# A change to a kernel

A Trainium2 kernel in raw Bass. Each change is traced through the code before it is run; then its result is given, and at the end why.

## The inputs

From the reference program:

~~~python
kernel_name = 'mk_flamingo_gated_d1_seqx_r8_686d32'
~~~

The reference program's inputs, by name, type and shape:

~~~text
x: float32 [16, 56, 256]
ctx_2048: float32 [16, 1500, 256]
mask_BxS2_ik0: int32 [16, 1500]
g_xattn: float32 [1]
g_ffn: float32 [1]
L0_xattn_Wq: float32 [256, 256]
L0_xattn_bq: float32 [256]
L0_xattn_Wk: float32 [256, 256]
L0_xattn_bk: float32 [256]
L0_xattn_Wv: float32 [256, 256]
L0_xattn_bv: float32 [256]
L0_xattn_Wo: float32 [256, 256]
L0_xattn_bo: float32 [256]
L0_xattn_ln_gamma: float32 [256]
L0_xattn_ln_beta: float32 [256]
L0_xattn_residual_scale: float32 []
L0_ffn_router_gate: float32 [8, 256]
L0_ffn_expert_gate_up: float32 [8, 256, 256]
L0_ffn_expert_down: float32 [8, 128, 256]
~~~

## The kernel

This version passes the check below. Parts that the changes do not touch are left out, as marked.

~~~python
from contextlib import ExitStack
import numpy as np
import concourse.bass as bass
from concourse import mybir
F32 = mybir.dt.float32
F32R = mybir.dt.float32r
U8 = mybir.dt.uint8
I32 = mybir.dt.int32
ALU = mybir.AluOpType
ACT = mybir.ActivationFunctionType
AX_X = mybir.AxisListType.X
P = 128
B, S, H = 16, 56, 256
T = 1500
NH, HD = 16, 16
HALVES = H // P
CHUNKS = 6
CT = T // CHUNKS
TT = 125
TPC = CT // TT
NT = T // TT
HH = NH // HALVES
HALF = HH * S
QG = 4
QH = NH // QG
QW = QH * S
ROWS = B * S
PAIRS = B // 2
R2 = 2 * S
RPH = PAIRS // 2
HR = ROWS // 2
GROUPS = 4
SLOTS = NH // GROUPS
ACC = SLOTS * S
NE, FF = 8, 128
EPS_LN = 1e-5
CLIP = 50.0
E_HI, E_LO = float(np.exp(50.0)), float(np.exp(-50.0))
LIM = 10000.0
def flamingo(nc, x_d, ctx_d, mask_d, gx_d, gf_d, wq_d, bq_d, wk_d, bk_d, wv_d, bv_d, wo_d, bo_d,
             gamma_d, beta_d, rs_d, router_d, gate_up_d, down_d, out_d):
    with ExitStack() as ctx:
        def sb(name, shape, dt=F32):
            return ctx.enter_context(nc.sbuf_tensor(name, shape, dt))
        def sem(name):
            return ctx.enter_context(nc.semaphore(name))
        def after(engine, semaphore, count):
            if isinstance(count, int) and count <= 0:
                return
            engine.wait_ge(semaphore, count)
# ... lines 51 to 54 left out
        den_select = sb("den_select", [P, P])
        later_expert = sb("later_expert", [P, NE, NE])
        eps, minus_half, three_halves = (sb(n, [R2, PAIRS]) for n in ("eps", "minus_half", "three_halves"))
        spare, passed = sb("spare", [P, 2]), sb("passed", [P, CHUNKS])
        wk_hi, wk_lo, wv_hi, wv_lo = (sb(n, [P, HALVES, H], F32R) for n in ("wk_hi", "wk_lo", "wv_hi", "wv_lo"))
        wq, wk, wv = (sb(n, [P, HALVES, H]) for n in ("wq", "wk", "wv"))
        wo = sb("wo", [P, SLOTS, H])
        bq, bk = sb("bq", [P, HALVES]), sb("bk", [P // 2, QG])
        bv, bo, gamma, beta = (sb(n, [P, H]) for n in ("bv", "bo", "gamma", "beta"))
        router = sb("router", [P, HALVES, NE])
        gate_up, down = sb("gate_up", [P, NE, HALVES, 2, FF]), sb("down", [P, NE, H])
        gates = sb("gates", [P, 3])
# ... lines 67 to 83 left out
        delta = sb("delta", [R2, H])
# ... lines 85 to 107 left out
        bank = ctx.enter_context(nc.psum_tensor("bank", [P, 8, 512], F32))
        S_BANK = [0, 2]
        K_BANK = [2, 3]
        MISC_BANK = 5
        V_BANK = [4, 6]
        ACC_BANK = 7
        GU_BANK = [0, 2]
        D_BANK = [4, 6]
        acc = bank[:, ACC_BANK, 0:ACC]
        DEN_BANK = 0
        x_in = [sem(f"x_in{n}") for n in range(2)]
        mask_in, bias_in, small_in, late_in = (sem(n) for n in ("mask_in", "bias_in", "small_in", "late_in"))
# ... lines 120 to 122 left out
        ident_ready, consts = sem("ident_ready"), sem("consts")
        w_hi, w_lo = sem("w_hi"), sem("w_lo")
        chunk_high, chunk_low = sem("chunk_high"), sem("chunk_low")
        wo_clear, v_ones = sem("wo_clear"), sem("v_ones")
# ... lines 127 to 144 left out
        epi = sem("epi")
        delta_step, delta_scaled, x_updated = sem("delta_step"), sem("delta_scaled"), sem("x_updated")
# ... lines 147 to 151 left out
        def den_of(n):
            return bank[:, n, 256:256 + ACC]
        def read_code(engine, b):
            value = engine.value_load(code[0:1, bass.ds(b, 1)], min_val=0, max_val=CODE * (B * CHUNKS + 1))
            bits = [(value >> c) & 1 for c in range(CODE_BITS)]
            counts = [value >> CODE_BITS]
            for c in range(CHUNKS):
                counts.append(counts[-1] + bits[c])
            return bits, counts
        def build_qbd(engine, builder, b, parity, n, pair):
            after(engine, batch_mm, b - 1)
            engine.wait_ge(q_placed, 8 * pair + 4 * (n + 1))
            q = q_rep[n][:, :, S * parity:S * (parity + 1)].unsqueeze(2).broadcast_to([P, QG, QH, S])
            mask = head_mask[:].unsqueeze(1).unsqueeze(3).broadcast_to([P, QG, QH, S])
            builder.tensor_tensor(qbd[parity][n][:], q, mask, ALU.mult).then_inc(qbd_ready, 1)
        AHEAD = {0: (), 1: (0,), 2: (), 3: (1,), 4: (2, 3), 5: (4, 5)}
        X_TILES = [(0,), (1, 2), (3, 4), (5, 6), (7,)]
        H_TILES = [(0, 1), (2, 3), (4, 5), (6, 7)]
        def use_x(n):
            return n + 1 if n else 0
        def use_q(pair):
            return 2 * pair + 4 if not isinstance(pair, int) or pair else 1
        def use_o(pair):
            return 2 * pair + 7 if not isinstance(pair, int) or pair < PAIRS - 1 else USE_H[2] + 1
        USE_H = [2 * PAIRS + 4, 2 * PAIRS + 5, 2 * PAIRS + 7, 2 * PAIRS + 9]
        USE_R = [2 * PAIRS + 6, 2 * PAIRS + 10]
        def root_of(pair):
            return pair + 2 if not isinstance(pair, int) or pair < PAIRS - 1 else pair + 3
        H_ROOT = [PAIRS + 1, PAIRS + 3]
        CODE_BITS = 2 * CHUNKS
        CODE = 1 << CODE_BITS
        NEWTON = 7
        Q_STEPS, DELTA_STEPS = 5, 9
        block = ctx.enter_context(nc.Block())
        @block.sync
        def _(sp):
# ... lines 188 to 192 left out
            sp.dma_start(wv[:], wv_d).then_inc(wv_in, 16)
            sp.dma_start(bv[:], bv_d.partition_broadcast(P)).then_inc(bv_in, 16)
            for c in range(CHUNKS):
                sp.dma_start(ctxT[c][:], ctx_d[0, c]).then_inc(ctx_in[c], 16)
            for c in range(CHUNKS):
                sp.dma_start(ctxT[CHUNKS + c][:], ctx_d[1, c]).then_inc(ctx_in[CHUNKS + c], 16)
            sp.wait_ge(wo_clear, 1)
            for j in range(GROUPS):
                sp.dma_start(wo[2 * HD * j:2 * HD * j + HD], wo_d[j]).then_inc(late_in, 16)
            for tile, source in ((bo, bo_d), (gamma, gamma_d), (beta, beta_d)):
                sp.dma_start(tile[:], source.partition_broadcast(P)).then_inc(late_in, 16)
            for tile, source in ((router, router_d), (gate_up, gate_up_d), (down, down_d)):
                sp.dma_start(tile[:], source).then_inc(late_in, 16)
            with sp.Fori(1, PAIRS) as pair:
                for odd in range(2):
# ... lines 208 to 217 left out
        LATE = 16 * (GROUPS + 6)
        @block.gpsimd
        def _(pool):
            pool.dma_start(mask_i[0:TT], mask_d).then_inc(mask_in, 16)
            for tile, source in ((bq, bq_d), (bk, bk_d)):
                pool.dma_start(tile[:], source).then_inc(bias_in, 16)
            nc.gpsimd.memset(ident[:], 0.0).then_inc(ident_ready, 1)
            nc.gpsimd.memset(eps[:], EPS_LN).then_inc(ident_ready, 1)
            nc.gpsimd.memset(minus_half[:], -0.5).then_inc(ident_ready, 1)
            nc.gpsimd.memset(three_halves[:], 1.5).then_inc(ident_ready, 1)
            pool.wait_ge(ident_ready, 4)
            nc.gpsimd.affine_select(out=ident[:], in_=ident[:], compare_op=ALU.not_equal, fill=1.0, base=0,
                                    pattern=[[-1, P]], channel_multiplier=1).then_inc(ident_ready, 1)
            def inverse_root(n, ready, count, var, root):
                w = var.shape[-1]
                v_e, t = var_eps[:, 0:w], newton[:, 0:w]
                pool.wait_ge(ready, count)
                after(pool, newton_step, NEWTON * n)
                steps = [(v_e, var, eps[:, 0:w], ALU.add), (root, v_e, minus_half[:, 0:w], ALU.pow),
                         (t, root, root, ALU.mult), (t, t, v_e, ALU.mult), (t, t, minus_half[:, 0:w], ALU.mult),
                         (t, t, three_halves[:, 0:w], ALU.add), (root, root, t, ALU.mult)]
                for k, (out, in0, in1, op) in enumerate(steps):
                    if k:
                        pool.wait_ge(newton_step, NEWTON * n + k)
                    nc.gpsimd.tensor_tensor(out, in0, in1, op).then_inc(newton_step, 1)
            inverse_root(0, x_moments, 1, moments[:, 0:1, 1], rstd[:, 0:1])
            nc.gpsimd.memset(code_weights[:], 1.0).then_inc(weights_ready, 1)
            w_code, w_own = code_weights[:, 0:B], code_weights[:, B:2 * B]
            pool.wait_ge(weights_ready, 1)
            nc.gpsimd.affine_select(out=w_code, in_=w_code, compare_op=ALU.is_ge, fill=0.0, base=-1,
                                    pattern=[[CHUNKS, B]], channel_multiplier=-1).then_inc(weights_ready, 1)
            pool.wait_ge(weights_ready, 2)
            nc.gpsimd.tensor_scalar(w_code, w_code, float(CODE), None, ALU.mult).then_inc(weights_ready, 1)
            for c in range(CODE_BITS):
                pool.wait_ge(weights_ready, 3 + c)
                nc.gpsimd.affine_select(out=w_code, in_=w_code, compare_op=ALU.not_equal, fill=float(1 << c), base=c,
                                        pattern=[[CHUNKS, B]], channel_multiplier=-1).then_inc(weights_ready, 1)
            pool.wait_ge(weights_ready, 3 + CODE_BITS)
            nc.gpsimd.affine_select(out=w_own, in_=w_own, compare_op=ALU.is_ge, fill=0.0, base=0,
                                    pattern=[[-CHUNKS, B]], channel_multiplier=1).then_inc(weights_ready, 1)
            pool.wait_ge(weights_ready, 4 + CODE_BITS)
            nc.gpsimd.affine_select(out=w_own, in_=w_own, compare_op=ALU.is_ge, fill=0.0, base=CHUNKS - 1,
                                    pattern=[[CHUNKS, B]], channel_multiplier=-1).then_inc(weights_ready, 1)
            nc.gpsimd.memset(head_of[:], 1.0).then_inc(consts, 1)
            pool.wait_ge(consts, 1)
            nc.gpsimd.affine_select(out=head_of[:], in_=head_of[:], compare_op=ALU.is_ge, fill=0.0, base=0,
                                    pattern=[[-HD, HH]], channel_multiplier=1).then_inc(consts, 1)
            pool.wait_ge(consts, 2)
            nc.gpsimd.affine_select(out=head_of[:], in_=head_of[:], compare_op=ALU.is_ge, fill=0.0, base=HD - 1,
                                    pattern=[[HD, HH]], channel_multiplier=-1).then_inc(consts, 1)
            pool.wait_ge(consts, 3)
            nc.gpsimd.tensor_tensor(head_mask[:], head_of[:, 0:QH], head_of[:, QH:HH], ALU.add).then_inc(mask_made, 1)
            inverse_root(1, x_moments, PAIRS, moments[:, 1:PAIRS, 1], rstd[:, 1:PAIRS])
            def delta_of(pair):
                inverse_root(root_of(pair), delta_step, DELTA_STEPS * pair + 8, delta_moments[:, 1:2], delta_rstd[:])
                pool.wait_ge(delta_step, DELTA_STEPS * pair + 9)
                nc.gpsimd.tensor_tensor(delta[:], delta[:], gamma[0:R2], ALU.mult).then_inc(delta_scaled, 1)
                pool.wait_ge(delta_scaled, 2 * pair + 1)
                nc.gpsimd.tensor_tensor(delta[:], delta[:], beta[0:R2], ALU.add).then_inc(delta_scaled, 1)
            for n, source in enumerate((gx_d, gf_d, rs_d)):
                pool.dma_start(gates[:, n:n + 1], source.partition_broadcast(P)).then_inc(small_in, 16)
            nc.gpsimd.memset(den_select[:], 0.0).then_inc(consts, 1)
            nc.gpsimd.memset(later_expert[:], 1.0).then_inc(consts, 1)
            nc.gpsimd.memset(wo[:], 0.0).then_inc(wo_clear, 1)
            pool.wait_ge(consts, 5)
            sel = den_select[:].rearrange("k (j m) -> k j m", j=GROUPS)
            nc.gpsimd.affine_select(out=sel, in_=sel, compare_op=ALU.not_equal, fill=1.0, base=-HD,
                                    pattern=[[-2 * HD, GROUPS], [0, 2 * HD]], channel_multiplier=1).then_inc(consts, 1)
            nc.gpsimd.affine_select(out=later_expert[:], in_=later_expert[:], compare_op=ALU.is_ge, fill=0.0,
                                    base=-1, pattern=[[1, NE], [-1, NE]], channel_multiplier=0).then_inc(consts, 1)
            for n in range(2):
                pool.wait_ge(qbd_ready, 2)
                build_qbd(pool, nc.gpsimd, 1, 1, n, 0)
            pool.wait_ge(late_in, LATE)
            with pool.Fori(0, PAIRS - 1) as pair:
                for n in range(2):
                    build_qbd(pool, nc.gpsimd, 2 * pair + 2, 0, n, pair + 1)
                for n in range(2):
                    build_qbd(pool, nc.gpsimd, 2 * pair + 3, 1, n, pair + 1)
                delta_of(pair)
            LAST = PAIRS - 1
            inverse_root(H_ROOT[0], h_moments, LAST, moments[:, 0:LAST, 1], rstd[:, 0:LAST])
            delta_of(LAST)
            inverse_root(H_ROOT[1], h_moments, PAIRS, moments[:, LAST:PAIRS, 1], rstd[:, LAST:PAIRS])
        CONSTS = 7
        SMALL = 16 * 3
        @block.tensor
        def _(pe):
            def transposes(tiles, use, ready, count):
                pe.wait_ge(ready, count)
                after(pe, misc_out, use)
                w = R2 * len(tiles)
                for k in range(HALVES):
                    for j, t in enumerate(tiles):
                        mm = nc.tensor.transpose(bank[:, MISC_BANK, w * k + R2 * j:w * k + R2 * (j + 1)],
                                                 normed[:, t, P * k:P * (k + 1)], ident[0:R2, 0:R2])
                mm.then_inc(misc_mm, 1)
            def x_transposes(n):
                transposes(X_TILES[n], use_x(n), x_clean, X_TILES[n][-1] + 1)
            def h_transposes(n):
                transposes(H_TILES[n], USE_H[n], h_normal, H_TILES[n][-1] + 1)
            def queries(pair):
                pe.wait_ge(misc_out, use_q(pair))
                for m in range(HALVES):
                    for k in range(HALVES):
                        mm = nc.tensor.matmul(bank[:, MISC_BANK, R2 * m:R2 * (m + 1)], wq[:, k, P * m:P * (m + 1)],
                                              rowsT[:, k, bass.ds(pair * R2, R2)],
                                              start=(k == 0), stop=(k == HALVES - 1))
                mm.then_inc(misc_mm, 1)
            def project_out(pair):
                pe.wait_ge(epi, 6 * pair + 6)
                pe.wait_ge(misc_out, use_o(pair))
                for slot in range(SLOTS):
                    mm = nc.tensor.matmul(bank[0:R2, MISC_BANK, 0:H], ctx_pair[:, slot].rearrange("p b s -> p (b s)"),
                                          wo[:, slot, :], start=(slot == 0), stop=(slot == SLOTS - 1))
                mm.then_inc(misc_mm, 1)
            def route(h):
                pe.wait_ge(misc_out, USE_R[h])
                for t in range(RPH):
                    r0 = HR * h + R2 * t
                    for k in range(HALVES):
                        mm = nc.tensor.matmul(bank[0:R2, MISC_BANK, NE * t:NE * (t + 1)], rowsT[:, k, r0:r0 + R2],
                                              router[:, k, :], start=(k == 0), stop=(k == HALVES - 1))
                mm.then_inc(misc_mm, 1)
            def find_general():
                pe.wait_ge(any_ready, 2)
                nc.tensor.matmul(bank[0:B * CHUNKS, 0, 0:1], chunk_any[0:TT], ones[0:TT], start=True,
                                 stop=True).then_inc(any_mm, 1)
            def encode():
                pe.wait_ge(weights_ready, 5 + CODE_BITS)
                pe.wait_ge(general_ready, 1)
                nc.tensor.matmul(bank[0:1, 1, 0:2 * B], general[:], code_weights[:], start=True,
                                 stop=True).then_inc(code_mm, 1)
            def k_proj(n, g):
                for m in range(HALVES):
                    terms = [(w, t, k) for w, t in ((wk_lo, ctx_hi), (wk_hi, ctx_lo), (wk_hi, ctx_hi))
                             for k in range(HALVES)]
                    for j, (w, t, k) in enumerate(terms):
                        mm = nc.tensor.matmul(bank[:, K_BANK[m], 0:CT], w[:, k, P * m:P * (m + 1)], t[n][:, k, :],
                                              start=(j == 0), stop=(j == len(terms) - 1))
                    mm.then_inc(k_mm, 1)
            def v_proj(n, t):
                t0 = TT * t
                terms = [(x, w, k) for x, w in ((ctx_lo, wv_hi), (ctx_hi, wv_lo), (ctx_hi, wv_hi)) for k in range(HALVES)]
                for j, (x, w, k) in enumerate(terms):
                    mm = nc.tensor.matmul(bank[0:TT, V_BANK[t], 0:H], x[n][:, k, t0:t0 + TT], w[:, k, :],
                                          start=(j == 0), stop=(j == len(terms) - 1))
                mm.then_inc(v_mm, 1)
            def scores(parity, t):
                for g in range(QG):
                    col = QW * (g % 2)
                    for n in range(2):
                        mm = nc.tensor.matmul(bank[0:TT, S_BANK[t] + g // 2, col:col + QW],
                                              k_split[:, g, TT * t:TT * (t + 1)], qbd[parity][n][:, g],
                                              start=(n == 0), stop=(n == 1))
                mm.then_inc(s_mm, 1)
            def p_v(v_rows, p_rows, p_heads, semaphore):
                for slot in range(SLOTS):
                    for j in range(GROUPS):
                        h = GROUPS * slot + j
                        p_cols = p_rows[:, S * h:S * (h + 1)] if p_heads else p_rows
                        mm = nc.tensor.matmul(acc[2 * HD * j:2 * HD * j + HD + 1, S * slot:S * (slot + 1)],
                                              v_rows[:, h, 0:HD + 1], p_cols, start=False, stop=False,
                                              skip_group_check=True)
                mm.then_inc(semaphore, 1)
            def attend_chunk(b, parity, c, g):
                pe.wait_ge(chunk_low, CHUNKS * b + c + 1)
                k_proj(c, g)
# ... lines 386 to 397 left out
            def sum_v_of_masked(b):
                pe.wait_ge(total_ready, b + 1)
                for k in range(HALVES):
                    mm = nc.tensor.matmul(bank[0:1, V_BANK[1], 0:H], ctx_total[:, k:k + 1], wv[:, k, :],
                                          start=(k == 0), stop=(k == HALVES - 1))
                mm.then_inc(v_sum_mm, 1)
            def masked_chunks(b):
                pe.wait_ge(v_masked_out, b + 1)
                p_v(v_masked, p_masked[:], False, batch_mm)
            def denominators(b, den_bank):
                pe.wait_ge(acc_out, b + 1)
                nc.tensor.matmul(den_of(den_bank), den_select[:], acc_sb[:], start=True, stop=True,
                                 skip_group_check=True).then_inc(den_mm, 1)
            def batch(b, parity, work, first=False, last=False):
                bits, g = read_code(pe, b)
                if not first:
                    denominators(b - 1, DEN_BANK)
                nc.tensor.matmul(acc, zero_row[0:1, 0:P], zero_row[:], start=True, stop=False, skip_group_check=True)
                for c in range(CHUNKS):
                    with pe.If(bits[c] > 0):
                        attend_chunk(b, parity, c, g[c])
                    work(c)
                masked_chunks(b)
                if not last:
                    sum_v_of_masked(b + 1)
            def first_work(c):
                for n in {1: (1,), 2: (2,), 3: (3, 4)}.get(c, ()):
                    x_transposes(n)
            def odd_work(pair, c):
                if c == 0:
                    queries(pair + 1)
            def even_work(pair, c):
                if c == 2:
                    project_out(pair)
            def last_work(c):
                if c == 5:
                    h_transposes(0)
                    h_transposes(1)
                    route(0)
                    h_transposes(2)
            find_general()
            pe.wait_ge(ident_ready, 5)
            x_transposes(0)
            pe.wait_ge(wq_in, 16)
            queries(0)
            encode()
            pe.wait_ge(w_hi, 2)
            pe.wait_ge(w_lo, 2)
            pe.wait_ge(consts, CONSTS)
            pe.wait_ge(v_ones, TPC + 3)
            pe.wait_ge(counts_ready, 2)
            sum_v_of_masked(0)
            batch(0, 0, first_work, first=True)
            pe.wait_ge(late_in, LATE)
            with pe.Fori(0, PAIRS - 1) as pair:
# ... lines 453 to 455 left out
            def expert_in(s):
                h, e = s // NE, s % NE
                after(pe, act_out, s - 1)
                for g in range(2):
                    for k in range(HALVES):
                        mm = nc.tensor.matmul(bank[:, GU_BANK[s % 2] + g, 0:HR], gate_up[:, e, k, g, :],
                                              rowsT[:, k, HR * h:HR * (h + 1)],
                                              start=(k == 0), stop=(k == HALVES - 1))
                mm.then_inc(gu_mm, 1)
            def expert_out(s):
                e = s % NE
                pe.wait_ge(act_out, s + 1)
                for n in range(2):
                    after(pe, d_out, RPH * (s - 1) + 2 * (n + 1))
                    for k in range(2):
                        t = 2 * n + k
                        mm = nc.tensor.matmul(bank[0:R2, D_BANK[n], H * k:H * (k + 1)],
                                              act[:, s % 2, R2 * t:R2 * (t + 1)], down[:, e, :], start=True, stop=True)
                    mm.then_inc(d_mm, 1)
# ... lines 475 to 490 left out
        def _(act_e):
            def k_high(g):
                for m in range(HALVES):
                    act_e.wait_ge(k_mm, HALVES * g + m + 1)
                    for a in range(2):
                        n = 2 * m + a
                        nc.scalar.activation(k_split[0:64, n, :], bank[64 * a:64 * (a + 1), K_BANK[m], 0:CT],
                                             ACT.Identity, bias=bk[:, n:n + 1]).then_inc(k_hi, 1)
            def read_chunk(b, turn, parity, c, general, done):
                n = CHUNKS * parity + c
                with act_e.If(general > 0):
                    act_e.wait_ge(ctx_in[n], 16 * turn + 16)
                    act_e.wait_ge(v_mm, 1 + TPC * done)
                    nc.scalar.copy(ctx_hi[c][:], ctxT[n][:]).then_inc(chunk_high, 1)
                with act_e.Else():
                    act_e.wait_ge(ctx_in[n], 16 * turn + 16)
                    after(act_e, total_ready, b)
                    after(act_e, chunk_high, CHUNKS * b + c)
# ... lines 509 to 511 left out
                    ins.then_inc(chunk_high, 1)
            def exps(parity, c, g):
                for t in range(TPC):
                    i = TPC * c + t
                    act_e.wait_ge(s_mm, TPC * g + t + 1)
                    banks = bank[0:TT, S_BANK[t]:S_BANK[t] + HALVES, 0:HALF]
                    nc.scalar.activation(p[t][:].rearrange("t (m n) -> t m n", m=HALVES), banks, ACT.Exp,
                                         bias=mask_bias[0:TT, parity, i:i + 1],
                                         scale=mask_scale[0:TT, parity, i:i + 1]).then_inc(exp_out, 1)
            def copy_transposes(tiles, use):
                act_e.wait_ge(misc_mm, use + 1)
                w = R2 * len(tiles)
                nc.scalar.copy(rowsT[:, :, R2 * tiles[0]:R2 * tiles[0] + w],
                               bank[:, MISC_BANK, 0:HALVES * w].rearrange("p (k n) -> p k n", k=HALVES)
                               ).then_inc(misc_out, 1)
            def q_bias(pair):
                act_e.wait_ge(misc_mm, use_q(pair) + 1)
                for m in range(HALVES):
                    ins = nc.scalar.activation(q_raw[:, m], bank[:, MISC_BANK, R2 * m:R2 * (m + 1)], ACT.Identity,
                                               bias=bq[:, m:m + 1])
                ins.then_inc(misc_out, 1)
            def q_highs(pair):
                act_e.wait_ge(q_step, Q_STEPS * (pair + 1))
                nc.scalar.copy(q_high[:], fix[:, 0:HALVES * R2].rearrange("p (m r) -> p m r", m=HALVES)).then_inc(q_hi, 1)
            def place_queries(pair, n):
                act_e.wait_ge(q_lo, pair + 1)
                after(act_e, qbd_ready, 4 * pair)
                source = q_high[:].bitcast(F32) if n == 0 else q_rest[:]
                for a in range(2):
                    for copy in range(2):
                        out = q_rep[n][64 * copy:64 * (copy + 1)].rearrange("p (m a) r -> p m a r", a=2)[:, :, a]
                        nc.scalar.copy(out, source[64 * a:64 * (a + 1)]).then_inc(q_placed, 1)
            def acc_copy(b):
                act_e.wait_ge(batch_mm, b + 1)
                nc.scalar.copy(acc_sb[:], acc).then_inc(acc_out, 1)
            def den_copy(b, den_bank):
                act_e.wait_ge(den_mm, b + 1)
                nc.scalar.copy(den_sb[:], den_of(den_bank)).then_inc(den_out, 1)
            def batch(b, parity, turn, work, first=False, last=False):
                bits, g = read_code(act_e, b)
                if not first:
                    acc_copy(b - 1)
                    den_copy(b - 1, DEN_BANK)
                for c in range(CHUNKS):
                    with act_e.If(bits[c] > 0):
                        k_high(g[c])
                        act_e.wait_ge(mask_ready, b + 1)
                        exps(parity, c, g[c])
                    for r in () if last else AHEAD[c]:
                        read_chunk(b + 1, turn + parity, 1 - parity, r, bits[CHUNKS + r], g[r + 1])
                    work(c)
            def first_work(c):
                for n in {1: (1,), 2: (2,), 3: (3, 4)}.get(c, ()):
                    copy_transposes(X_TILES[n], use_x(n))
            def odd_work(pair, c):
                if c == 0:
                    q_bias(pair + 1)
                if c == 5:
                    q_highs(pair + 1)
                    place_queries(pair + 1, 0)
                    place_queries(pair + 1, 1)
            def last_work(c):
                if c == 5:
                    for n in range(2):
                        copy_transposes(H_TILES[n], USE_H[n])
                    exps_of_logits(0)
                    copy_transposes(H_TILES[2], USE_H[2])
            def exps_of_logits(h):
                act_e.wait_ge(shifted, h + 1)
                nc.scalar.activation(probs[:, RPH * h:RPH * (h + 1)], logits[:, RPH * h:RPH * (h + 1)],
                                     ACT.Exp).then_inc(e_out, 1)
            copy_transposes(X_TILES[0], use_x(0))
            act_e.wait_ge(bias_in, 32)
            q_bias(0)
            act_e.wait_ge(wk_in, 16)
            nc.scalar.copy(wk_hi[:], wk[:]).then_inc(w_hi, 1)
            act_e.wait_ge(wv_in, 16)
            nc.scalar.copy(wv_hi[:], wv[:]).then_inc(w_hi, 1)
            q_highs(0)
            place_queries(0, 0)
            place_queries(0, 1)
            act_e.wait_ge(counts_ready, 2)
            bits, _ = read_code(act_e, 0)
            for c in range(CHUNKS):
                read_chunk(0, 0, 0, c, bits[c], 0)
            act_e.wait_ge(small_in, SMALL)
            nc.scalar.activation(tanhs[:], gates[:, 0:2], ACT.Tanh).then_inc(tanh_ready, 1)
            batch(0, 0, 0, first_work, first=True)
            with act_e.Fori(0, PAIRS - 1) as pair:
# ... lines 601 to 605 left out
            for s in range(2 * NE):
                act_e.wait_ge(gu_mm, s + 1)
                after(act_e, act_out, s - 1)
                nc.scalar.activation(silu[:, s % 2], bank[:, GU_BANK[s % 2], 0:HR], ACT.Silu).then_inc(silu_out, 1)
# ... lines 610 to 614 left out
        def _(dve):
            count = [0]
            def step(ins):
                count[0] += 1
                ins.then_inc(chain, 1)
                dve.wait_ge(chain, count[0])
            def stand_still(semaphore, count):
                dve.wait_ge(semaphore, count)
                nc.vector.tensor_copy(spare[:, 0:1], spare[:, 1:2])
            def clean(t, f, g, m, semaphore, done, part):
                if part == 0:
                    nc.vector.tensor_scalar(f, t, 0.0, LIM, ALU.max, ALU.min).then_inc(semaphore, 1)
                    nc.vector.tensor_scalar(g, t, 0.0, -LIM, ALU.min, ALU.max).then_inc(semaphore, 1)
                    nc.vector.tensor_scalar(m, t, 0.0, 0.0, ALU.mult, ALU.is_equal).then_inc(semaphore, 1)
                if part == 1:
                    dve.wait_ge(semaphore, done + 2)
                    nc.vector.tensor_tensor(f, f, g, ALU.add).then_inc(semaphore, 1)
                    stand_still(semaphore, done + 4)
                    nc.vector.copy_predicated(f, m, t).then_inc(semaphore, 1)
            def moments_of(tiles, ready):
                for t in tiles:
                    ins = nc.vector.bn_stats(stats[:, t, :], x_sb[:, t])
                step(ins)
                for t in tiles:
                    nc.vector.bn_aggr(moments[:, t, :], stats[:, t, :]).then_inc(ready, 1)
            def normalise_rows(t, root, ready):
                dve.wait_ge(newton_step, NEWTON * (root + 1))
                nc.vector.tensor_scalar(normed[:, t], x_sb[:, t], moments[:, t, 0:1], rstd[:, t:t + 1],
                                        ALU.subtract, ALU.mult).then_inc(ready, 1)
            def rest_of_chunk(b, parity, c, general, done):
                n = CHUNKS * parity + c
                with dve.If(general > 0):
                    dve.wait_ge(chunk_high, CHUNKS * b + c + 1)
                    dve.wait_ge(v_mm, 1 + TPC * done)
                    after(dve, total_ready, b)
                    nc.vector.memset(ctx_sums[:, :, c:c + 1], 0.0).then_inc(sum_step, 1)
                    nc.vector.tensor_tensor(ctx_lo[c][:], ctxT[n][:], ctx_hi[c][:].bitcast(F32),
                                            ALU.subtract).then_inc(chunk_low, 1)
                with dve.Else():
                    nc.vector.tensor_copy(passed[:, c:c + 1], spare[:, 1:2]).then_inc(chunk_low, 1)
            def k_low(g):
                for m in range(HALVES):
                    for a in range(2):
                        n = 2 * m + a
                        dve.wait_ge(k_hi, QG * g + n + 1)
                        nc.vector.scalar_tensor_tensor(k_split[64:128, n, :], bank[64 * a:64 * (a + 1), K_BANK[m], 0:CT],
                                                       bk[:, n:n + 1], k_split[0:64, n, :].bitcast(F32),
                                                       ALU.add, ALU.subtract).then_inc(k_lo, 1)
            def clean_queries(pair, part):
                dve.wait_ge(misc_out, use_q(pair) + 1)
                w = HALVES * R2
                clean(q_raw[:].rearrange("p m r -> p (m r)"), fix[:, 0:w], fix_neg[:, 0:w], finite[:, 0:w],
                      q_step, Q_STEPS * pair, part)
            def low_queries(pair):
                dve.wait_ge(q_hi, pair + 1)
                nc.vector.tensor_tensor(q_rest[:], fix[:, 0:HALVES * R2].rearrange("p (m r) -> p m r", m=HALVES),
                                        q_high[:].bitcast(F32), ALU.subtract).then_inc(q_lo, 1)
            def mask_of(b, parity):
                after(dve, acc_out, b - 1)
                cols = attend[0:TT, bass.ds(b * NT, NT)]
                nc.vector.tensor_scalar(mask_scale[0:TT, parity], cols, HD ** -0.5, None, ALU.mult)
                nc.vector.tensor_scalar(mask_bias[0:TT, parity], cols, 1.0, CLIP, ALU.subtract,
                                        ALU.mult).then_inc(mask_ready, 1)
            def v_copy(g, t):
                dve.wait_ge(v_mm, 1 + TPC * g + t + 1)
                nc.vector.tensor_tensor(v[t][:, :, 0:HD],
                                        bank[0:TT, V_BANK[t], 0:H].rearrange("t (h d) -> t h d", h=NH),
                                        bv[0:TT].rearrange("t (h d) -> t h d", h=NH), ALU.add).then_inc(v_out, 1)
            def p_clip(g, t):
                dve.wait_ge(exp_out, TPC * g + t + 1)
                nc.vector.tensor_scalar(p[t][:], p[t][:], E_HI, E_LO, ALU.min, ALU.max).then_inc(p_out, 1)
            def total_of_masked(b):
                dve.wait_ge(chunk_high, CHUNKS * (b + 1))
                dve.wait_ge(chunk_low, CHUNKS * (b + 1))
                after(dve, v_sum_mm, b)
                nc.vector.tensor_reduce(ctx_total[:], ctx_sums[:], AX_X, ALU.add).then_inc(total_ready, 1)
            def v_of_masked(b):
                dve.wait_ge(v_sum_mm, b + 1)
                rows = masked_rows[0:1, bass.ds(b, 1)]
                after(dve, batch_mm, b)
                nc.vector.tensor_copy(v_masked[0:1, :, HD:HD + 1], rows.unsqueeze(1).broadcast_to([1, NH, 1]))
                nc.vector.tensor_copy(masked_now[:], rows).then_inc(now_step, 1)
                dve.wait_ge(now_step, b + 1)
                nc.vector.scalar_tensor_tensor(v_masked[0:1, :, 0:HD], bv[0:1].rearrange("t (h d) -> t h d", h=NH),
                                               masked_now[:], bank[0:1, V_BANK[1], 0:H].rearrange("t (h d) -> t h d", h=NH),
                                               ALU.mult, ALU.add).then_inc(v_masked_out, 1)
            def normalise(b, parity, part):
                dve.wait_ge(den_out, b + 1)
                if part == 0:
                    nc.vector.scalar_tensor_tensor(inv_den[:], den_sb[:], 1e-8, den_sb[:], ALU.mult,
                                                   ALU.add).then_inc(epi, 1)
                if part == 1:
                    dve.wait_ge(epi, 3 * b + 1)
                    nc.vector.reciprocal(inv_den[:], inv_den[:]).then_inc(epi, 1)
                if part == 2:
                    dve.wait_ge(epi, 3 * b + 2)
                    nc.vector.tensor_tensor(ctx_pair[:, :, parity],
                                            acc_sb[:].rearrange("p (r s) -> p r s", r=SLOTS),
                                            inv_den[:].rearrange("p (r s) -> p r s", r=SLOTS),
                                            ALU.mult).then_inc(epi, 1)
            def delta_clean(pair, part):
                if part == 0:
                    dve.wait_ge(misc_mm, use_o(pair) + 1)
                    nc.vector.tensor_tensor(delta[:], bank[0:R2, MISC_BANK, 0:H], bo[0:R2], ALU.add).then_inc(misc_out, 1)
                    dve.wait_ge(misc_out, use_o(pair) + 1)
                clean(delta[:], fix[0:R2], fix_neg[0:R2], finite[0:R2], delta_step, DELTA_STEPS * pair, part)
            def delta_moments_of(pair):
                done = DELTA_STEPS * pair
                dve.wait_ge(delta_step, done + 5)
                nc.vector.tensor_scalar(delta[:], fix[0:R2], rscale[0:R2], None, ALU.mult).then_inc(delta_step, 1)
                dve.wait_ge(delta_step, done + 6)
                nc.vector.bn_stats(delta_stats[:], delta[:]).then_inc(delta_step, 1)
                stand_still(delta_step, done + 7)
                nc.vector.bn_aggr(delta_moments[:], delta_stats[:]).then_inc(delta_step, 1)
            def delta_normalise(pair):
                dve.wait_ge(newton_step, NEWTON * (root_of(pair) + 1))
                nc.vector.tensor_scalar(delta[:], delta[:], delta_moments[:, 0:1], delta_rstd[:],
                                        ALU.subtract, ALU.mult).then_inc(delta_step, 1)
            def add_delta(pair):
                dve.wait_ge(delta_scaled, 2 * pair + 2)
                x_tile = x_sb[:, bass.ds(pair, 1)].rearrange("p a h -> p (a h)")
                nc.vector.scalar_tensor_tensor(x_tile, delta[:], tanhs[0:R2, 0:1], x_tile,
                                               ALU.mult, ALU.add).then_inc(x_updated, 1)
            def shift_logits(h):
                half = logits[:, RPH * h:RPH * (h + 1)]
                dve.wait_ge(misc_mm, USE_R[h] + 1)
                nc.vector.tensor_copy(half, bank[0:R2, MISC_BANK, 0:RPH * NE].rearrange("p (r e) -> p r e", r=RPH)
                                      ).then_inc(misc_out, 1)
                dve.wait_ge(misc_out, USE_R[h] + 1)
                step(nc.vector.tensor_reduce(row_max[:], half, AX_X, ALU.max))
                nc.vector.tensor_tensor(half, half, row_max[:].unsqueeze(2).broadcast_to([R2, RPH, NE]),
                                        ALU.subtract).then_inc(shifted, 1)
            def expert_ranks(h):
                by_row = [R2, RPH, NE]
                pr, wt = probs[:, RPH * h:RPH * (h + 1)], weight[:, RPH * h:RPH * (h + 1)]
                dve.wait_ge(e_out, h + 1)
                step(nc.vector.tensor_reduce(row_sum[:], pr, AX_X, ALU.add))
                step(nc.vector.reciprocal(row_inv[:], row_sum[:]))
                step(nc.vector.tensor_tensor(pr, pr, row_inv[:].unsqueeze(2).broadcast_to(by_row), ALU.mult))
                pairs = [R2, RPH, NE, NE]
                mine, other = pr.unsqueeze(3).broadcast_to(pairs), pr.unsqueeze(2).broadcast_to(pairs)
                step(nc.vector.tensor_tensor(above[:], other, mine, ALU.is_gt))
                step(nc.vector.tensor_tensor(ties[:], other, mine, ALU.is_equal))
                step(nc.vector.tensor_tensor(ties[:], ties[:], later_expert[0:R2].unsqueeze(1).broadcast_to(pairs),
                                             ALU.mult))
                step(nc.vector.tensor_tensor(above[:], above[:], ties[:], ALU.add))
            def expert_weights(h):
                by_row = [R2, RPH, NE]
                pr, wt = probs[:, RPH * h:RPH * (h + 1)], weight[:, RPH * h:RPH * (h + 1)]
                step(nc.vector.tensor_reduce(wt, above[:], AX_X, ALU.add))
                step(nc.vector.tensor_scalar(wt, wt, 1.5, None, ALU.is_lt))
                step(nc.vector.tensor_tensor(wt, wt, pr, ALU.mult))
                step(nc.vector.tensor_reduce(row_sum[:], wt, AX_X, ALU.add))
                step(nc.vector.reciprocal(row_inv[:], row_sum[:]))
                step(nc.vector.tensor_tensor(wt, wt, row_inv[:].unsqueeze(2).broadcast_to(by_row), ALU.mult))
            def batch(b, parity, work, first=False, last=False):
                bits, g = read_code(dve, b)
                for c in range(CHUNKS):
                    if c == 0:
                        v_of_masked(b)
                    with dve.If(bits[c] > 0):
                        k_low(g[c])
                        v_copy(g[c], 0)
                        v_copy(g[c], 1)
                        p_clip(g[c], 0)
                        p_clip(g[c], 1)
                    for r in () if last else AHEAD[c]:
                        rest_of_chunk(b + 1, 1 - parity, r, bits[CHUNKS + r], g[r + 1])
                    if c == CHUNKS - 1 and not last:
                        total_of_masked(b + 1)
                    if c == 0 and not last:
                        mask_of(b + 1, 1 - parity)
                    if c == 1 and not first:
                        for part in range(3):
                            normalise(b - 1, 1 - parity, part)
                    work(c)
            def clean_rows(t):
                dve.wait_ge(x_normal, t + 1)
                step(nc.vector.tensor_scalar(fix[0:R2], normed[:, t], 0.0, None, ALU.max))
                nc.vector.scalar_tensor_tensor(normed[:, t], normed[:, t], 0.0, fix[0:R2], ALU.min,
                                               ALU.add).then_inc(x_clean, 1)
            def first_work(c):
                for t in {0: (1, 2), 1: (3, 4), 2: (5, 6, 7)}.get(c, ()):
                    normalise_rows(t, 1, x_normal)
                    clean_rows(t)
            def odd_work(pair, c):
                if c == 4:
                    clean_queries(pair + 1, 0)
                    clean_queries(pair + 1, 1)
                if c == 5:
                    low_queries(pair + 1)
            def even_work(pair, c):
                if c == 3:
                    delta_clean(pair, 0)
                    delta_clean(pair, 1)
                    delta_moments_of(pair)
                if c == 4:
                    delta_normalise(pair)
                if c == 5:
                    add_delta(pair)
            def last_work(c):
                if c in (0, 1):
                    moments_of(range(RPH) if c == 0 else range(RPH, PAIRS - 1), h_moments)
                if c in (4, 5):
                    for t in range(RPH) if c == 4 else range(RPH, PAIRS - 1):
                        normalise_rows(t, H_ROOT[0], h_normal)
                if c == 5:
                    shift_logits(0)
            nc.vector.memset(spare[:], 0.0).then_inc(spare_clear, 1)
            dve.wait_ge(spare_clear, 1)
            nc.vector.memset(ones[:], 1.0).then_inc(any_ready, 1)
            nc.vector.memset(zero_row[:], 0.0).then_inc(v_ones, 1)
            nc.vector.memset(v_masked[:], 0.0).then_inc(v_ones, 1)
            nc.vector.memset(p_masked[:], E_LO).then_inc(v_ones, 1)
            nc.vector.memset(masked_now[:], 0.0).then_inc(v_mm, 1)
            for n in range(TPC):
                nc.vector.memset(v[n][:], 1.0).then_inc(v_ones, 1)
            dve.wait_ge(mask_in, 16)
            step(nc.vector.tensor_copy(attend[0:TT], mask_i[0:TT]))
            step(nc.vector.tensor_scalar(attend[0:TT], attend[0:TT], 0.5, None, ALU.is_gt))
            nc.vector.tensor_reduce(chunk_any[0:TT], attend[0:TT].rearrange("t (n i) -> t n i", i=TPC), AX_X,
                                    ALU.max).then_inc(any_ready, 1)
            dve.wait_ge(any_mm, 1)
            nc.vector.tensor_scalar(general[:], bank[0:B * CHUNKS, 0, 0:1], 0.5, None, ALU.is_gt).then_inc(general_ready, 1)
            dve.wait_ge(x_in[0], 16)
            moments_of((0,), x_moments)
            normalise_rows(0, 0, x_normal)
            clean_rows(0)
            dve.wait_ge(x_in[1], 16)
            moments_of(range(1, PAIRS), x_moments)
            dve.wait_ge(w_hi, 1)
# ... lines 846 to 853 left out
            nc.vector.tensor_scalar(masked_rows[:], code_f[:, B:2 * B], -float(CT), float(T), ALU.mult,
                                    ALU.add).then_inc(counts_ready, 1)
            dve.wait_ge(w_hi, 2)
            nc.vector.tensor_tensor(wv_lo[:], wv[:], wv_hi[:].bitcast(F32), ALU.subtract).then_inc(w_lo, 1)
# ... lines 858 to 860 left out
            mask_of(0, 0)
            dve.wait_ge(small_in, SMALL)
            step(nc.vector.tensor_scalar(rscale[:], gates[:, 2:3], 0.0, 0.3, ALU.max, ALU.min))
            dve.wait_ge(bv_in, 16)
# ... lines 865 to 880 left out
            def gate(s):
                dve.wait_ge(silu_out, s + 1)
                after(dve, d_mm, 2 * (s - 1))
                nc.vector.tensor_tensor(act[:, s % 2], silu[:, s % 2], bank[:, GU_BANK[s % 2] + 1, 0:HR],
                                        ALU.mult).then_inc(act_out, 1)
            def add_expert(s):
                for t in range(RPH):
                    n, r, e = RPH * s + t, RPH * (s // NE) + t, s % NE
                    dve.wait_ge(d_mm, n // 2 + 1)
                    out, share = bank[0:R2, D_BANK[t // 2], H * (t % 2):H * (t % 2 + 1)], weight[:, r, e:e + 1]
                    if e == 0:
                        nc.vector.tensor_scalar(y[:, r], out, share, None, ALU.mult).then_inc(d_out, 1)
                    else:
                        dve.wait_ge(d_out, n - RPH + 1)
                        nc.vector.scalar_tensor_tensor(y[:, r], out, share, y[:, r], ALU.mult, ALU.add).then_inc(d_out, 1)
            def finish(h):
                dve.wait_ge(d_out, ROWS // R2 * NE // 2 * (h + 1))
                half = x_sb[:, RPH * h:RPH * (h + 1)].rearrange("p r h -> p (r h)")
                nc.vector.scalar_tensor_tensor(half, y[:, RPH * h:RPH * (h + 1)].rearrange("p r h -> p (r h)"),
                                               tanhs[0:R2, 1:2], half, ALU.mult, ALU.add).then_inc(y_done, 1)
            gate(0)
            expert_weights(0)
# ... lines 903 to 927 left out
def kernel(x, ctx_2048, mask_BxS2_ik0, g_xattn, g_ffn, L0_xattn_Wq, L0_xattn_bq, L0_xattn_Wk, L0_xattn_bk,
# ... lines 929 to 932 left out
    def rows_by_block(w):
        return np.asarray(w).T.reshape(HALVES, P, -1).transpose(1, 0, 2)
# ... lines 935 to 952 left out
    args = [nc.dram_tensor(k, a.shape, mybir.dt.from_np(a.dtype), kind="ExternalInput").ap() for k, a in arrays.items()]
    args.append(nc.dram_tensor("out_dram", (ROWS, H), F32, kind="ExternalOutput").ap())
# ... lines 955 to 958 left out
~~~

## The check

Each version is built for the chip and then run in the instruction-level simulator with its race detector on. The run must end, and the outputs must be finite and agree with the reference within bounds. A version can fail by a data race, a semaphore race, a deadlock, NaN or inf, wrong values, a read of memory that it has not written, or a refusal by the build. The simulator fills memory that was never written with NaN and refuses most reads of bytes that still belong to an earlier tile.

## Change 1, to the kernel above

~~~diff
--- before.py
+++ after.py
@@ -270,21 +270,6 @@
             inverse_root(1, x_moments, PAIRS, moments[:, 1:PAIRS, 1], rstd[:, 1:PAIRS])
             def delta_of(pair):
                 inverse_root(root_of(pair), delta_step, DELTA_STEPS * pair + 8, delta_moments[:, 1:2], delta_rstd[:])
-                pool.wait_ge(delta_step, DELTA_STEPS * pair + 9)
-                nc.gpsimd.tensor_tensor(delta[:], delta[:], gamma[0:R2], ALU.mult).then_inc(delta_scaled, 1)
-                pool.wait_ge(delta_scaled, 2 * pair + 1)
-                nc.gpsimd.tensor_tensor(delta[:], delta[:], beta[0:R2], ALU.add).then_inc(delta_scaled, 1)
-            for n, source in enumerate((gx_d, gf_d, rs_d)):
-                pool.dma_start(gates[:, n:n + 1], source.partition_broadcast(P)).then_inc(small_in, 16)
-            nc.gpsimd.memset(den_select[:], 0.0).then_inc(consts, 1)
-            nc.gpsimd.memset(later_expert[:], 1.0).then_inc(consts, 1)
-            nc.gpsimd.memset(wo[:], 0.0).then_inc(wo_clear, 1)
-            pool.wait_ge(consts, 5)
-            sel = den_select[:].rearrange("k (j m) -> k j m", j=GROUPS)
-            nc.gpsimd.affine_select(out=sel, in_=sel, compare_op=ALU.not_equal, fill=1.0, base=-HD,
-                                    pattern=[[-2 * HD, GROUPS], [0, 2 * HD]], channel_multiplier=1).then_inc(consts, 1)
-            nc.gpsimd.affine_select(out=later_expert[:], in_=later_expert[:], compare_op=ALU.is_ge, fill=0.0,
-                                    base=-1, pattern=[[1, NE], [-1, NE]], channel_multiplier=0).then_inc(consts, 1)
             for n in range(2):
                 pool.wait_ge(qbd_ready, 2)
                 build_qbd(pool, nc.gpsimd, 1, 1, n, 0)
@@ -325,7 +310,7 @@
                                               start=(k == 0), stop=(k == HALVES - 1))
                 mm.then_inc(misc_mm, 1)
             def project_out(pair):
-                pe.wait_ge(epi, 6 * pair + 6)
+                pe.wait_ge(epi, 6 * pair + 7)
                 pe.wait_ge(misc_out, use_o(pair))
                 for slot in range(SLOTS):
                     mm = nc.tensor.matmul(bank[0:R2, MISC_BANK, 0:H], ctx_pair[:, slot].rearrange("p b s -> p (b s)"),
@@ -427,7 +412,7 @@
                 if c == 0:
                     queries(pair + 1)
             def even_work(pair, c):
-                if c == 2:
+                if c == 5:
                     project_out(pair)
             def last_work(c):
                 if c == 5:
@@ -543,6 +528,7 @@
                         nc.scalar.copy(out, source[64 * a:64 * (a + 1)]).then_inc(q_placed, 1)
             def acc_copy(b):
                 act_e.wait_ge(batch_mm, b + 1)
+                act_e.wait_ge(epi, 3 * b + 1)
                 nc.scalar.copy(acc_sb[:], acc).then_inc(acc_out, 1)
             def den_copy(b, den_bank):
                 act_e.wait_ge(den_mm, b + 1)
@@ -704,10 +690,10 @@
                     nc.vector.scalar_tensor_tensor(inv_den[:], den_sb[:], 1e-8, den_sb[:], ALU.mult,
                                                    ALU.add).then_inc(epi, 1)
                 if part == 1:
-                    dve.wait_ge(epi, 3 * b + 1)
+                    dve.wait_ge(epi, 3 * b + 2)
                     nc.vector.reciprocal(inv_den[:], inv_den[:]).then_inc(epi, 1)
                 if part == 2:
-                    dve.wait_ge(epi, 3 * b + 2)
+                    dve.wait_ge(epi, 3 * b + 3)
                     nc.vector.tensor_tensor(ctx_pair[:, :, parity],
                                             acc_sb[:].rearrange("p (r s) -> p r s", r=SLOTS),
                                             inv_den[:].rearrange("p (r s) -> p r s", r=SLOTS),
@@ -731,6 +717,10 @@
                 nc.vector.tensor_scalar(delta[:], delta[:], delta_moments[:, 0:1], delta_rstd[:],
                                         ALU.subtract, ALU.mult).then_inc(delta_step, 1)
             def add_delta(pair):
+                dve.wait_ge(delta_step, DELTA_STEPS * pair + 9)
+                nc.vector.tensor_tensor(delta[:], delta[:], gamma[0:R2], ALU.mult).then_inc(delta_scaled, 1)
+                dve.wait_ge(delta_scaled, 2 * pair + 1)
+                nc.vector.tensor_tensor(delta[:], delta[:], beta[0:R2], ALU.add).then_inc(delta_scaled, 1)
                 dve.wait_ge(delta_scaled, 2 * pair + 2)
                 x_tile = x_sb[:, bass.ds(pair, 1)].rearrange("p a h -> p (a h)")
                 nc.vector.scalar_tensor_tensor(x_tile, delta[:], tanhs[0:R2, 0:1], x_tile,
@@ -784,7 +774,7 @@
                         total_of_masked(b + 1)
                     if c == 0 and not last:
                         mask_of(b + 1, 1 - parity)
-                    if c == 1 and not first:
+                    if c == (5 if parity and not last else 1) and not first:
                         for part in range(3):
                             normalise(b - 1, 1 - parity, part)
                     work(c)
@@ -804,16 +794,14 @@
                 if c == 5:
                     low_queries(pair + 1)
             def even_work(pair, c):
-                if c == 3:
+                if c == 5:
                     delta_clean(pair, 0)
                     delta_clean(pair, 1)
                     delta_moments_of(pair)
-                if c == 4:
                     delta_normalise(pair)
-                if c == 5:
                     add_delta(pair)
             def last_work(c):
-                if c in (0, 1):
+                if c in (0, 3):
                     moments_of(range(RPH) if c == 0 else range(RPH, PAIRS - 1), h_moments)
                 if c in (4, 5):
                     for t in range(RPH) if c == 4 else range(RPH, PAIRS - 1):
@@ -824,6 +812,7 @@
             dve.wait_ge(spare_clear, 1)
             nc.vector.memset(ones[:], 1.0).then_inc(any_ready, 1)
             nc.vector.memset(zero_row[:], 0.0).then_inc(v_ones, 1)
+            nc.vector.memset(passed[:], 0.0).then_inc(epi, 1)
             nc.vector.memset(v_masked[:], 0.0).then_inc(v_ones, 1)
             nc.vector.memset(p_masked[:], E_LO).then_inc(v_ones, 1)
             nc.vector.memset(masked_now[:], 0.0).then_inc(v_mm, 1)
~~~

### Trace

**1. The diff in order.**
- Pool, `delta_of`: loses the gamma and beta operations on `delta` (two `delta_scaled` increments) and the `delta_step` wait.
- Pool, same hunk: loses three DMAs into `gates` (`small_in`), memsets of `den_select`, `later_expert` (`consts`) and `wo` (`wo_clear`), the wait `consts >= 5`, and two `affine_select` (`consts`).
- PE `project_out`: wait on `epi` becomes `6 * pair + 7`; its call moves from c == 2 to c == 5.
- ACT `acc_copy`: new wait `epi >= 3 * b + 1`.
- DVE `normalise`: waits rise by one; its place in non-last odd batches becomes c == 5.
- DVE `add_delta`: gains the two operations on `delta`.
- DVE `even_work` gathers at c == 5; `last_work` moves the second `moments_of` to c == 3.
- DVE start: `memset(passed)` increments `epi`.

**2. Does `epi` still count correctly?** The memset gives 1 before any batch. `normalise(0)` part 0 gives 2, part 1 waits for `3*0+2 = 2` and gives 3, part 2 waits for 3 and gives 4. For b = 7, the base is 1 + 21 = 22; part 0 gives 23, part 1 waits for 23, part 2 waits for 24 and gives 25. For b = 15, base 46, the waits are 47 and 48, ending at 49. `project_out(0)` needs `normalise(1)` finished, which is 7, and it waits for 7; pair 7 waits for 49. The shift by one is consistent.

**3. Can the new `acc_copy` wait cycle?** `acc_copy(0)` needs `epi >= 1`, which the early memset gives. `acc_copy(b - 1)`, issued at the start of ACT batch b, needs `3(b-1)+1`, the end of `normalise(b-2)`, which DVE issues in batch b-1, before it enters batch b. With b = 2 that is 4, given by `normalise(0)` at c == 5 of DVE batch 1. That needs `den_out >= 1`, made by ACT at the start of its batch 1. No cycle arises among these printed lines. The wait also keeps `acc_sb` from being overwritten while part 2 still reads it.

**4. Is the new memset of `passed` legal and ordered?** `passed` is [P, CHUNKS] F32 in SBUF, and a memset on the Vector engine is legal there. The printed accesses to it are `tensor_copy` writes in `rest_of_chunk` on the same engine. It is a write followed by writes on that engine, with no printed reader. The Trainium skill, on VectorE's DRAIN, says the next operation does not start until the pipe empties, and warns only that this is no fence for a read after a write; what orders these writes here is DVE's own wait on `chain` in `step`, on an operation issued after the memset and before `rest_of_chunk`.

**5. Do the moved `delta` operations have their operands and order?** `delta_normalise` takes `delta_step` to `9 * pair + 9`. `add_delta` waits for that value, multiplies by `gamma[0:R2]`, waits for `delta_scaled >= 2 * pair + 1`, adds `beta[0:R2]`, and the old line waits for `2 * pair + 2`. For pair 0 the values are 9, 1, 2; for pair 3, 36, 7, 8; for pair 7, 72, 15, 16. The operands are [112, 256] in SBUF, all starting at partition 0. Their data comes from SP under `late_in`; whether DVE waits on that before its first use is in left-out lines. The arithmetic of the semaphores closes, but the source of gamma and beta depends on SP, taken up in step 7.

**6. Who now increments `consts`?** The printed increments left are the memset of `head_of` (1), and its two `affine_select` (2 and 3). The removed block supplied 4 and 5 by the memsets of `den_select` and `later_expert`, and 6 and 7 by the two `affine_select`. `CONSTS = 7` is unchanged, and the passing code's printed increments sum to exactly 7. The PE, before its first batch, still runs `pe.wait_ge(consts, CONSTS)`. The semaphore ends at 3, so PE stops there. Could the block have been moved elsewhere by the diff? The hunk offsets settle it: the first hunk begins at 270 on both sides, the next at 325 against 310, which is exactly the 15 removed lines, and all later offsets are accounted for by the lines seen. No hunk adds the block back, and the unprinted regions are untouched.

**7. Who now increments `wo_clear`?** Its only printed increment was `nc.gpsimd.memset(wo[:], 0.0).then_inc(wo_clear, 1)`. SP runs `sp.wait_ge(wo_clear, 1)` before the `wo`, `bo`, `gamma`, `beta`, `router`, `gate_up` and `down` loads. With the value at 0, SP never issues them, `late_in` stays at 0 against `LATE = 160`, and Pool stops at `pool.wait_ge(late_in, LATE)` if it gets that far. Gamma and beta are therefore never loaded, and equally never read.

**8. Who now increments `small_in`?** The three removed DMAs gave 3 * 16 = 48 = `SMALL`. ACT waits `act_e.wait_ge(small_in, SMALL)` before the tanh and before batch 0. DVE waits for the same value after `mask_of(0, 0)`. Both see 0. Thus four engines, PE, SP, ACT and DVE, each stop at a wait with no printed producer, and Pool follows through `late_in`.

**9. Can another fault be met before the stop?** Would `den_select`, `later_expert`, `wo` or `gates` be read unwritten? `den_select` is read in `denominators`, behind PE's `consts` wait; `gates` is read behind `small_in`; `wo` is read in `project_out`, in batches after that; `later_expert` is read in `expert_ranks`, after DVE's `small_in` wait. All are unreachable. Pool's remaining early lines, `build_qbd(1, 1, n, 0)` after `qbd_ready >= 2`, keep their own waits: `q_placed >= 4` and 8. The removed lines gave them no operand, since `head_mask` is produced after `consts >= 3`, which is still reached.

**10. The other moves, briefly.** `project_out` at c == 5 and `delta_clean` at c == 5 use `misc_mm >= use_o(pair) + 1`, unchanged numbers. Since `odd_work` and `even_work` are called from different batches, the order of the MISC bank uses stays queries then project_out. The loop body calling them is left out, so nothing more is claimed. `moments_of` at c == 3 for tiles 4 to 6 still precedes its root's use at c == 4 and 5: `normalise_rows` waits on `newton_step`, which Pool raises only after `h_moments >= 7`. None of these is reached anyway.

**11. Weighing.** The changed `epi` counts and the moved `delta` work hold as far as printed lines go. The removed Pool block took with it every increment that `wo_clear` and `small_in` had and four of the seven of `consts`, while the waits on 1, 48 and 7 remain. These failures are certain on every schedule and come before the first batch, ahead of any read of the missing data. The forecast is that the engines wait for ever, with the SP wait on `wo_clear` and the PE wait on `consts` among the first never met.

Verdict before the run: it deadlocks (chance of passing: 1 in 100).

### Result

The version deadlocked.

~~~text
DeadlockException: Deadlock detected!
simulate(): machine quiescent with 7 timeline(s) still parked — deadlock:
  The program has branches, so an instruction said to be still to come may never run.
  Core 0: SP is stuck at I-71 (DMACopy, kernel.py:201): wo_clear (Sem130) is 0 and must be >= 1. Nothing found on this core adds to it.
  Core 0: PE is stuck at I-460 (EventSemaphore, just before kernel.py:386): consts (Sem125) is 3 and must be >= 7. Everything found on this core that adds to it has run; PL I-301 (TensorScalarAffineSelect, kernel.py:266) is the last in program order.
  Core 0: ACT is stuck at I-3646 (Activation, kernel.py:584): small_in (Sem104) is 0 and must be >= 48. Nothing found on this core adds to it.
  Core 0: DVE is stuck at I-5373 (TensorScalarPtr, kernel.py:852): small_in (Sem104) is 0 and must be >= 48. Nothing found on this core adds to it.
  Core 0: PL is stuck at I-327 (RegisterMove, just after kernel.py:166): late_in (Sem105) is 0 and must be >= 160. SP I-71 (DMACopy, kernel.py:201) would add 16, but SP is stuck at it; 9 more instructions would add to it.
~~~

## Trying a fix

Steps 6, 7 and 8 found it: the deleted Pool setup leaves PE at `consts` 3 of 7, SP at `wo_clear` 0 of 1, ACT and DVE at `small_in` 0 of 48; Pool's `late_in` 0 of 160 follows. The repair restores that setup, leaving the `delta` operations on DVE.

~~~diff
--- before.py
+++ after.py
@@ -271,4 +271,15 @@
             def delta_of(pair):
                 inverse_root(root_of(pair), delta_step, DELTA_STEPS * pair + 8, delta_moments[:, 1:2], delta_rstd[:])
+            for n, source in enumerate((gx_d, gf_d, rs_d)):
+                pool.dma_start(gates[:, n:n + 1], source.partition_broadcast(P)).then_inc(small_in, 16)
+            nc.gpsimd.memset(den_select[:], 0.0).then_inc(consts, 1)
+            nc.gpsimd.memset(later_expert[:], 1.0).then_inc(consts, 1)
+            nc.gpsimd.memset(wo[:], 0.0).then_inc(wo_clear, 1)
+            pool.wait_ge(consts, 5)
+            sel = den_select[:].rearrange("k (j m) -> k j m", j=GROUPS)
+            nc.gpsimd.affine_select(out=sel, in_=sel, compare_op=ALU.not_equal, fill=1.0, base=-HD,
+                                    pattern=[[-2 * HD, GROUPS], [0, 2 * HD]], channel_multiplier=1).then_inc(consts, 1)
+            nc.gpsimd.affine_select(out=later_expert[:], in_=later_expert[:], compare_op=ALU.is_ge, fill=0.0,
+                                    base=-1, pattern=[[1, NE], [-1, NE]], channel_multiplier=0).then_inc(consts, 1)
             for n in range(2):
                 pool.wait_ge(qbd_ready, 2)
~~~

The restored lines bring `consts` to 7, `wo_clear` to 1 and `small_in` to 48, which lets SP raise `late_in` to 160. The risk is the later work that the stop hid. There, `epi` counts close at 7 for pair 0, `acc_copy` waits on the previous batch's `normalise`, and PE's `late_in` wait reaches DVE's reads of `gamma` and `beta` through `misc_mm`. Left-out lines that wait on `epi` or `delta_scaled` remain the main doubt. Chance of passing: 87 in 100.

The patched version passed the check.

The run confirms that the restored increments suffice and that the hidden later work, with the `epi` shift and the `delta` operations on DVE, passes the check; the patched version was not run on a chip. It cures the fault with the order the passing kernel had, and gives up no other part of the change. The forecast's doubt about left-out waits on `epi` or `delta_scaled` was a guess, and no fault showed there. Its path from PE's `late_in` wait to DVE's reads of `gamma` and `beta` rests on calls of `even_work` that are in left-out lines.

## Why change 1 failed

The rule is in the code: a `wait_ge` is met only if enough increments reach its semaphore, whatever the schedule. Before the change, the deleted Pool lines both made the data and supplied the increments that announced it. A chip would be harmed too (not run): the hang page of the Trainium skill lists an unsatisfiable set of semaphore waits as a cause of hangs.

The trace in hindsight. Steps 6 to 8 decided it, and the message confirms their values.

Step 8 is false in "each stop at a wait with no printed producer": PE's wait on `consts` has three printed producers, the `head_of` memset and its two `affine_select`, and lacks four. Step 6 had this right. Step 10 is false in saying that `project_out` uses `misc_mm >= use_o(pair) + 1`: that wait is in `delta_clean`, while `project_out` waits for `misc_out >= use_o(pair)` and then increments `misc_mm`. Step 4 is false in "warns only": the same passage on VectorE's DRAIN adds that a next operation that is not held starts earlier. The verdict rests on none of these.

Step 7 left open whether Pool reaches its `late_in` wait; the message shows that it does. Step 5 left the wait for gamma and beta open, and step 10 inferred the MISC bank order through left-out calls. The patched version keeps those lines and the `epi` shift, and its pass shows no fault in them under the simulator.

To carry over. When a change deletes or moves instructions that increment semaphores, sum the increments that remain for each of those semaphores and compare the sum with every wait on it, such as those for `CONSTS` and `SMALL`.
